# A change to a kernel

A Trainium2 kernel in raw Bass. Each change is traced through the code before it is run; then its result is given, and at the end why.

## The inputs

The reference program's inputs, by name, type and shape:

~~~text
x: float32 [1250, 512]
src: int32 [40000]
dst: int32 [40000]
edge_weight: float32 [40000]
L0_gnn_W_self: float32 [512, 512]
L0_gnn_W_neigh: float32 [512, 512]
L0_gnn_bias: float32 [512]
L0_gnn_gamma: float32 [512]
L0_gnn_beta: float32 [512]
L0_mix_Wq: float32 [512, 512]
L0_mix_bq: float32 [512]
L0_mix_Wk: float32 [512, 512]
L0_mix_bk: float32 [512]
L0_mix_Wv: float32 [512, 512]
L0_mix_bv: float32 [512]
L0_mix_Wo: float32 [512, 512]
L0_mix_bo: float32 [512]
L0_mix_W1: float32 [512, 256]
L0_mix_b1: float32 [256]
L0_mix_W2: float32 [256, 512]
L0_mix_b2: float32 [512]
L0_mix_g1: float32 [512]
L0_mix_be1: float32 [512]
L0_mix_g2: float32 [512]
L0_mix_be2: float32 [512]
L0_ffn_Wg: float32 [512, 16]
L0_ffn_bg: float32 [16]
L0_ffn_We: float32 [16, 512, 512]
L0_ffn_be: float32 [16, 512]
L1_gnn_W_conv: float32 [512, 128]
L1_gnn_b_conv: float32 [128]
L1_gnn_W_lin: float32 [128, 512]
L1_gnn_b_lin: float32 [512]
L1_mix_Wq: float32 [512, 512]
L1_mix_bq: float32 [512]
L1_mix_Wk: float32 [512, 512]
L1_mix_bk: float32 [512]
L1_mix_Wv: float32 [512, 512]
L1_mix_bv: float32 [512]
L1_mix_Wo: float32 [512, 512]
L1_mix_bo: float32 [512]
L1_mix_temperature: float32 [1]
L1_ffn_ln_g: float32 [512]
L1_ffn_ln_b: float32 [512]
L1_ffn_w_r: float32 [8, 512]
L1_ffn_b_r: float32 [8]
L1_ffn_W1: float32 [8, 512, 2048]
L1_ffn_b1: float32 [8, 2048]
L1_ffn_W2: float32 [8, 2048, 512]
L1_ffn_b2: float32 [8, 512]
~~~

## The kernel

This version passes the check below. Parts that the changes do not touch are left out, as marked.

~~~python
import math
from contextlib import ExitStack, contextmanager
import concourse.bass as bass
from concourse import mybir
ALU = mybir.AluOpType
ACT = mybir.ActivationFunctionType
F32 = mybir.dt.float32
F32R = mybir.dt.float32r
I32 = mybir.dt.int32
U32 = mybir.dt.uint32
BF16 = mybir.dt.bfloat16
AX_X = mybir.AxisListType.X
P = 128
D = 512
KD = D // P
NODES = 1250
NT = 125
T = NODES // NT
# ... lines 19 to 32 left out
PARTS = 3
ONE_HOT = T * BUCKET
CENTRE = ONE_HOT // 2
RING = 4
QUAD, DIGIT = 4, 6
# ... lines 38 to 41 left out
FULL = EDGES // P
REST = EDGES - FULL * P
DST = NB * BUCKET
BANKS = 4
# ... lines 46 to 60 left out
EXPERTS = 8
# ... lines 62 to 66 left out
class Steps:
    def __init__(self, engine, semaphore):
        self.engine, self.semaphore = engine, semaphore
        self.before, self.done, self.round, self.per_round = 0, 0, None, 0
    def count(self):
        if self.round is None:
            return self.before + self.done
        return self.round * self.per_round + (self.before + self.done)
    def step(self, instruction):
        instruction.then_inc(self.semaphore, 1)
        self.done += 1
    def settle(self):
        self.engine.wait_ge(self.semaphore, self.count())
    def link(self, instruction):
        self.step(instruction)
        self.settle()
    @contextmanager
    def rounds(self, n, per_round):
        self.before, self.done = self.before + self.done, 0
        with self.engine.Fori(0, n) as j:
            self.round, self.per_round = j, per_round
            yield j
            assert self.done == per_round, (self.done, per_round)
        self.before, self.done, self.round = self.before + n * per_round, 0, None
# ... lines 91 to 120 left out
def tile(a, t):
    return a[0:NT, t, :] if isinstance(t, int) else a[0:NT, bass.ds(t, 1), :].squeeze(1)
# ... lines 123 to 136 left out
    def sb(self, name, shape, dtype=F32):
        return self.stack.enter_context(self.nc.sbuf_tensor(self.prefix + name, shape, dtype))
# ... lines 139 to 153 left out
class Norm:
# ... lines 155 to 168 left out
    def variance(self, nc, steps, t=None):
        v = nc.vector
        mean, diff, var, std, rstd = (a[0:NT, :] if t is None else column(a, t)
                                      for a in (self.mean, self.diff, self.var, self.std, self.rstd))
        stats = self.stats[0:NT] if t is None else self.tile_stats(t)
        mean0, mean1, var0, var1 = ((stats[:, :, i] if t is None else stats[:, i:i + 1]) for i in (1, 4, 2, 5))
# ... lines 175 to 181 left out
        steps.engine.wait_ge(self.std_ready, 1 if t is None else t + 1)
# ... lines 183 to 187 left out
    def root(self, nc, act, t=None):
        act.wait_ge(self.var_ready, 1 if t is None else t + 1)
        std, var = (a[0:NT, :] if t is None else column(a, t) for a in (self.std, self.var))
        nc.scalar.activation(std, var, ACT.Sqrt).then_inc(self.std_ready, 1)
    def apply(self, nc, out, x, t):
        return nc.vector.tensor_scalar(out, x, column(self.mean, t), column(self.rstd, t),
                                       ALU.subtract, ALU.mult)
class Cut:
    def __init__(self, arena):
        self.arena, self.used = arena, 0
    def take(self, *shape):
        size = math.prod(shape)
        part = self.arena[:, self.used:self.used + size]
        self.used += size
        if len(shape) == 1:
            return part
        if len(shape) == 2:
            return part.rearrange("p (a b) -> p a b", a=shape[0])
        return part.rearrange("p (a b c) -> p a b c", a=shape[0], b=shape[1])
def twice(a):
    return a.unsqueeze(2).broadcast_to([a.shape[0], a.shape[1], 2])
class Positions:
    def __init__(self, nc, m, qkv, work, work2, turned, mixed_w, banks):
        cut = Cut(qkv[:].rearrange("p a t d -> p (a t d)"))
        self.hot = cut.take(NB * EP // 2).bitcast(BF16).rearrange("p (k n) -> p k n", k=BLOCKS)
        self.chosen = cut.take(BANKS, NB * BANK)
        self.same, self.from_own, self.from_bucket = (cut.take(CELL)[0:CELL] for _ in range(3))
        self.resume, self.upto, self.minus, self.prefix, self.over = (
            cut.take(QUARTERS, BLOCKS)[0:CELL] for _ in range(5))
        self.prefix_i = cut.take(QUARTERS, BLOCKS)[0:CELL].bitcast(I32)
        self.base_h = cut.take(QUARTERS * LOW)[0:CELL].bitcast(BF16).rearrange("p (q h k) -> p h q k", h=2, q=QUARTERS)
        self.base_rows = cut.take(QUARTERS * CELL // 2)[0:2 * LOW].bitcast(BF16)
        self.pick = cut.take(LOW // 2)[0:2 * LOW].bitcast(BF16)
        self.ident_h = cut.take(P // 2).bitcast(BF16)
        self.past = cut.take(QUARTERS, NG)[0:CELL]
        self.first_rows, self.first_row = cut.take(QUARTER)[0:CELL], cut.take(1)[0:CELL]
        self.part_h = cut.take(EP // 2).bitcast(BF16)
        self.groups, self.own_groups, self.groups_upto, self.last = (cut.take(QUARTERS)[0:CELL] for _ in range(4))
        self.groups_i = cut.take(QUARTERS)[0:CELL].bitcast(I32)
        self.table, self.end_row = cut.take(NG)[0:1], cut.take(QUARTERS, QUARTER)[0:1]
        self.quads = cut.take(NG // QUAD)[0:1]
        self.slots_i, self.words_i = cut.take(WORDS * WORD)[0:1].bitcast(I32), cut.take(WORDS)[0:1].bitcast(I32)
        self.numbers = cut.take(NG)[0:CELL]
        self.own_last = cut.take(QUARTERS, QUARTER)[0:CELL]
        assert cut.used <= 3 * T * D
        pieces = []
        for buffer in (work[:].rearrange("p u d -> p (u d)"), work2[:].rearrange("p u d -> p (u d)"),
                       turned[:].rearrange("p u k n -> p (u k n)")):
# ... lines 236 to 243 left out
        self.before, self.ones = m.sb("before_h", [P, P], BF16), m.sb("ones_h", [P, P], BF16)
# ... lines 245 to 255 left out
        names = ("padded dst_loaded loaded made filled zeroed hot_made counted cumulated negated totalled prefixed grouped offset "
                 "lasted past_made tabled base_made turned rowed picked placed taken slots_made chain")
        self.s = {n: m.sem("po_" + n) for n in names.split()}
    def load(self, sp, A, g):
        s = self.s
        for to, name, arrived in ((self.dst_i, "dst", s["dst_loaded"]), (self.src_i, "src", s["loaded"]),
                                  (self.weight, "edge_weight", s["loaded"])):
            sp.dma_start(to[:, 0:FULL], A[name][0:FULL * P].rearrange("(p e) -> p e", e=FULL)).then_inc(arrived, 16)
            if name == "dst":
                sp.wait_ge(s["padded"], 3)
            sp.dma_start(to[0:REST, FULL:FULL + 1], A[name][FULL * P:EDGES].rearrange("(p e) -> p e", e=1)).then_inc(arrived, 16)
# ... lines 267 to 309 left out
    def scatter(self, nc, pool, g):
        s = self.s
        pool.wait_ge(s["filled"], 16)
        for i, (n, first, last) in enumerate(UNITS):
            pool.wait_ge(s["slots_made"], i + 1)
            for e in range(n * SECTION + first * BANK, min(n * SECTION + last * BANK, FULL + 1)):
                rows = P if e < FULL else REST
                nc.gpsimd.indirect_dma_start(
                    g.sorted_edges, bass.IndirectOffsetOnAxis(ap=self.edge_slot[0:rows, e:e + 1], axis=0),
                    self.records[0:rows, e, :], None).then_inc(g.scattered, 16)
# ... lines 320 to 389 left out
        both = [CELL, QUARTERS, QUARTER]
# ... lines 391 to 432 left out
    def row_bases(self, nc, act):
        act.wait_ge(self.s["turned"], 1)
        nc.scalar.copy(self.base_rows, self.ps_base).then_inc(self.s["rowed"], 1)
    def count(self, pe, g):
# ... lines 437 to 460 left out
        last.then_inc(s["turned"], 1)
# ... lines 462 to 464 left out
        for i, (n, first, last) in enumerate(UNITS):
            if n > 1:
                pe.wait_ge(s["taken"], n)
            for j in range(first, last):
                bank = self.ps[0:P, n % 2, j, 0:NB * BANK]
                own = self.pick[:, n * BANKS + j:n * BANKS + j + 1]
                pe.matmul(bank, self.before[0:P, 0:P], self.hot[0:P, n * BANKS + j], start=True, stop=False)
                placed = pe.matmul(bank, own.broadcast_to([2 * LOW, P]), self.base_rows, start=False, stop=True)
# ... lines 473 to 480 left out
class Shared:
    def __init__(self, nc, stack):
        m = Memory(nc, stack)
        self.x, self.xn = None, m.sb("xn_rows", [P, T, D])
        self.ones, self.ident = m.sb("ones", [P, P]), m.sb("ident", [P, P])
        self.before, self.iota = m.sb("before", [P, P]), m.sb("iota", [P, ONE_HOT])
# ... lines 487 to 498 left out
        self.own = nc.dram_tensor("own", (NODES, D), F32).ap()
# ... lines 500 to 506 left out
def flow_attention(nc, A, g, arena):
    with ExitStack() as stack:
        m = Memory(nc, stack, "fa_")
        beta = m.sb("beta", [P, D])
        cut = Cut(arena)
        qkv = cut.take(3, T, D)
        q, k, v_ = (qkv[:, i] for i in range(3))
        work, work2, wo, w1, w2, mixed_w = (cut.take(*shape) for shape in (
            (2, D), (2, D), (KD, D), (KD, 2 * P), (2, D), (KD, D)))
        kv_t, k_sum, q_sum, b2 = cut.take(KD, P), cut.take(D), cut.take(D), cut.take(D)
# ... lines 517 to 527 stand in the diff
        sink, source = m.sb("sink", [P, T, HEADS]), m.sb("source", [P, T, HEADS])
        to_sink, to_source = m.sb("to_sink", [P, T, HEADS]), m.sb("to_source", [P, T, HEADS])
        share, e_sum = m.sb("share", [P, T, HEADS]), m.sb("e_sum", [P, HEADS])
        n1, n2, n3 = Norm(m, "n1"), Norm(m, "n2"), Norm(m, "n3")
        banks = m.psum("banks", [P, 8, D])
        ps_t = banks[:, 0:2, :]
        ps_a, ps_b, ps_c, ps_k, ps_q = (banks[:, i, :] for i in range(2, 7))
        ps_e = banks[:, 7, 0:HEADS]
        positions = Positions(nc, m, qkv, work, work2, turned, mixed_w, banks[:])
        lift = m.sb("lift", [P, T])
        names = ("weights lifted normed in_ready turned_out turned_ready q_done k_done v_done q_out k_out v_out q_ready k_ready "
# ... lines 539 to 541 left out
                 "tabled d_in d_turned d_ready d_done d_out f_in f_turned f_ready h_done h_ready f_done f_out chain")
# ... lines 543 to 545 left out
        late_turned, late_bank = k[:, 0:2, 0:KD * NT], banks[:, 7, 0:KD * NT]
        late_outputs = (ps_k, ps_q)
        def out(ps, t_rows=NT):
            return ps[0:NT, :]
        @block.sync
        def _(sp):
# ... lines 552 to 558 stand in the diff
            load_matrix(sp, w1, A["L0_mix_W1"], s["weights"])
            load_matrix(sp, w2, A["L0_mix_W2"], s["weights"])
            sp.dma_start(b1[:], A["L0_mix_b1"].rearrange("(k p) -> p k", p=P), allow_slow_non_contiguous=True).then_inc(s["weights"], 16)
            sp.wait_ge(s["weights"], 16 * 17)
            sp.wait_ge(g.x_loaded, 32)
            sp.wait_ge(s["v_done"], T + 2)
# ... lines 565 to 567 left out
            load_row(sp, rows["bq"], A["L0_gnn_bias"], s["late_weights"])
# ... lines 569 to 573 left out
            for t in range(T):
                for i, to in enumerate((g.neighbour, g.own)):
                    sp.wait_ge(s["side_copied"], 2 * t + i + 1)
                    for cut in ROW_CUTS:
                        sp.dma_start(to[tile_rows(cut, t)], side_out[cut, 2 * (t % 2) + i, :]).then_inc(s[f"side_stored{t % 2}"], 16)
# ... lines 579 to 589 left out
        def _(dve):
# ... lines 591 to 605 left out
            positions.ranks(nc, dve, c, [len(UNITS) - 1])
            for t in range(T):
                dve.wait_ge(s["normed"], t + 1)
                c.step(v.bn_stats(tile(n2.stats, t), tile(g.xn, t)))
            c.settle()
            n2.variance(nc, c)
# ... lines 612 to 620 stand in the diff
            def add_to_sums(t):
                for name, of, total in (("q", q, q_sum), ("k", k, k_sum)):
                    dve.wait_ge(s[name + "_ready"], t + 1)
                    if t > 1:
                        dve.wait_ge(s[name + "_summed"], t - 1)
                    v.tensor_tensor(total[r, :], tile(of, 0) if t == 1 else total[r, :], tile(of, t),
# ... lines 627 to 630 left out
            v.tensor_tensor(b2, b2, beta[:], ALU.add).then_inc(s["tabled"], 1)
            dve.wait_ge(s["tabled"], 1)
            for t in range(T):
# ... lines 634 to 641 left out
                add_bias("v", ps_c, v_, t)
            def softened(ps):
                c.step(v.tensor_scalar(ps[r, :], ps[r, :], FLOW_EPS, None, ALU.add))
            def dots(sink_to, source_to):
                with c.rounds(T // 2, 8) as j:
                    for u in range(2):
                        t = j * 2 + u
                        for buf, a, b_, to in ((work, q, ps_k, sink_to), (work2, k, ps_q, source_to)):
                            c.step(v.scalar_tensor_tensor(buf[r, u, :], tile(a, t), FLOW_EPS, b_[r, :], ALU.add, ALU.mult))
                    c.settle()
                    for u in range(2):
                        t = j * 2 + u
                        for buf, to in ((work, sink_to), (work2, source_to)):
                            c.step(v.reduce_sum(tile(to, t), heads(buf[r, u, :]), AX_X))
# ... lines 656 to 668 left out
            with c.rounds(T // 2, 0) as j:
                for u in range(2):
                    t = j * 2 + u
                    dve.wait_ge(s["scaled_used"], t + 1)
                    v.tensor_tensor(heads(work[r, u, :]), heads(tile(q, t)), over_head(tile(sink, t)),
# ... lines 674 to 685 left out
            with c.rounds(T // 2, 0) as j:
                for u in range(2):
                    t = j * 2 + u
                    dve.wait_ge(s["w_used"], t + 1)
                    v.tensor_tensor(heads(work[r, u, :]), heads(tile(v_, t)), over_head(tile(share, t)),
# ... lines 691 to 700 left out
            def scale_q(t, u):
                dve.wait_ge(s["d_turned"], t + 1)
                v.tensor_tensor(heads(work[r, u, :]), heads(tile(q, t)), over_head(tile(sink, t)),
                                ALU.mult).then_inc(s["d_in"], 1)
            def attended(t, u):
                dve.wait_ge(s["d_done"], t + 3)
                c.link(v.tensor_tensor(work2[r, u, :], out((ps_b, ps_c)[u]), rows["bo"][r, :], ALU.add))
                v.tensor_tensor(tile(v_, t), work2[r, u, :], tile(g.xn, t), ALU.add).then_inc(s["d_out"], 1)
                dve.wait_ge(s["d_out"], t + 2)
                c.step(v.bn_stats(n3.tile_stats(t), tile(v_, t)))
            scale_q(0, 0)
            scale_q(1, 1)
            for t in range(T):
                if t + 2 < T:
                    scale_q(t + 2, t % 2)
                attended(t, t % 2)
            c.settle()
# ... lines 718 to 735 stand in the diff
            c.settle()
        @block.scalar
        def _(act):
            positions.row_bases(nc, act)
            n1.root(nc, act)
            for t in range(T):
                act.wait_ge(s["lifted"], 1)
# ... lines 743 to 754 stand in the diff
                    nc.scalar.activation(tile(to, t), tile(to, t), ACT.Sigmoid).then_inc(s[name + "_ready"], 1)
            a = Steps(act, s["allocated"])
            staggered(a, 0, evacuate, sigmoids, nothing)
            def side(t):
                u = t % 2
                act.wait_ge(s["side_turned"], t + 1)
                act.wait_ge(s["v_done"], T + 2)
                nc.scalar.copy(turned[:, u].rearrange("p k n -> p (k n)"), ps_t[:, u, 0:KD * NT]).then_inc(s["side_ready"], 1)
                if t >= 2:
                    act.wait_ge(s[f"side_stored{u}"], 64 * (t // 2))
                for i, ps in enumerate((ps_a, ps_b)):
                    act.wait_ge(s["side_done"], 2 * t + i + 1)
                    nc.scalar.copy(side_out[0:NT, 2 * u + i, :], ps[0:NT, :]).then_inc(s["side_copied"], 1)
# ... lines 768 to 772 left out
            for i in range(KD):
                act.wait_ge(s["mix_done"], i + 1)
                nc.scalar.copy(mixed_w[:, i, :], (ps_b, ps_c)[i % 2]).then_inc(s["mix_out"], 1)
            def late_side(t, part):
                if part == "turn":
                    act.wait_ge(s["side_turned"], t + 1)
                    act.wait_ge(s["side_done"], 2 * t - 2)
                    nc.scalar.copy(late_turned[:, t % 2, :], late_bank).then_inc(s["side_ready"], 1)
# ... lines 781 to 784 left out
                nc.scalar.copy(side_out[0:NT, 2 * (t % 2) + part, :], late_outputs[part][0:NT, :]).then_inc(s["side_copied"], 1)
            def copy_d(t):
                copy_turned(s["d_turned"], s["d_ready"], s["d_done"], t, t % 2)
            copy_d(0)
            for t in range(T):
                if t + 1 < T:
                    copy_d(t + 1)
                for part in SIDE_IN_ATTEND.get(t, ()):
                    late_side(*part)
            n3.root(nc, act)
# ... lines 795 to 801 stand in the diff
                nc.scalar.activation(hidden[:, u, 0, :], ps_a[:, 0:NT], ACT.Gelu, bias=b1[:, 0:1]).then_inc(s["h_ready"], 1)
                nc.scalar.activation(hidden[:, u, 1, :], ps_b[:, 0:NT], ACT.Gelu, bias=b1[:, 1:2]).then_inc(s["h_ready"], 1)
            evacuate_ff(0, 0)
            for t in range(T):
                gelu(t, t % 2)
                if t + 1 < T:
                    evacuate_ff(t + 1, (t + 1) % 2)
                for part in SIDE_IN_FF.get(t, ()):
                    late_side(*part)
        @block.tensor
        def _(pe):
            for n in ("turned_out", "v_done", "scaled_used", "w_used", "d_turned", "d_done", "f_turned", "h_done", "f_done"):
                pe.sem_inc(s[n], 2)
            pe.sem_inc(s["q_out"], 1)
            pe.sem_inc(s["k_out"], 1)
            pe.sem_inc(s["v_out"], 1)
# ... lines 818 to 821 left out
            pe.wait_ge(s["weights"], 16 * 17)
            b = Steps(pe, s["allocated"])
            ones = g.ones[0:NT, :]
            def turn(ready, done, source):
                def f(t, u):
                    pe.wait_ge(ready, t + 1)
                    for i in range(KD):
                        last = pe.transpose(ps_t[:, u, i * NT:(i + 1) * NT], source[0:NT, u, i * P:(i + 1) * P],
                                            g.ident[0:NT, 0:NT])
                    last.then_inc(done, 1)
                return f
            def linear(ps, u, weight):
                for i in range(KD):
                    last = pe.matmul(ps[0:NT, :], turned[:, u, i, :], weight[:, i, :], start=(i == 0), stop=(i == KD - 1))
                return last
            def project(t, u):
                pe.wait_ge(s["turned_ready"], t + 1)
# ... lines 839 to 843 left out
            turn_in = turn(s["in_ready"], s["turned_out"], work)
# ... lines 845 to 853 left out
            def side(t):
# ... lines 855 to 859 left out
                for i in range(KD):
                    last = pe.transpose(ps_t[:, u, i * NT:(i + 1) * NT], g.xn[0:NT, t, i * P:(i + 1) * P],
# ... lines 862 to 864 left out
                for n, (ps, weight) in enumerate(((ps_a, w["Wq"]), (ps_b, w["Wk"]))):
                    if t:
                        pe.wait_ge(s["side_copied"], 2 * t - 1 + n)
                    for i in range(KD):
                        last = pe.matmul(ps[0:NT, :], turned[:, u, i, :], weight[:, i, :], start=(i == 0),
                                         stop=(n == 0 and i == KD - 1))
                    if n == 1:
                        last = pe.matmul(ps[0:NT, :], g.ones[0:1, 0:NT], rows["bq"][0:1, :], start=False, stop=True)
# ... lines 873 to 875 left out
            def add_scaled(t, u):
                pe.wait_ge(s["scaled_ready"], t * 2 + 2)
                pe.matmul(ps_q, ones, work[0:NT, u, :], start=is_tile(t, 0), stop=is_tile(t, T - 1))
# ... lines 879 to 887 left out
            def products(t, u):
                pe.wait_ge(s["w_ready"], t + 1)
                pe.matmul(ps_e, ones, tile(share, t), start=is_tile(t, 0), stop=is_tile(t, T - 1))
                for i in range(KD):
                    last = pe.matmul(ps_a[:, i * P:(i + 1) * P], work[0:NT, u, i * P:(i + 1) * P],
# ... lines 893 to 911 left out
            def late_side(t, part):
                if part == "turn":
                    pe.wait_ge(s["side_ready"], t)
                    for i in range(KD):
                        last = pe.transpose(late_bank[:, i * NT:(i + 1) * NT], g.xn[0:NT, t, i * P:(i + 1) * P], g.ident[0:NT, 0:NT])
# ... lines 917 to 924 left out
                if part == 1:
                    last = pe.matmul(ps[0:NT, :], g.ones[0:1, 0:NT], rows["bq"][0:1, :], start=False, stop=True)
                last.then_inc(s["side_done"], 1)
            turn_d = turn(s["d_in"], s["d_turned"], work)
            turn_d(0, 0)
            for t in range(T):
                if t + 1 < T:
                    turn_d(t + 1, (t + 1) % 2)
                attend(t, t % 2)
                for part in SIDE_IN_ATTEND.get(t, ()):
                    late_side(*part)
            for part in SIDE_BEHIND_ATTEND:
# ... lines 937 to 943 stand in the diff
                        last = pe.matmul(ps[:, 0:NT], w1[:, i, half * P:(half + 1) * P], turned[:, u, i, :],
                                         start=(i == 0), stop=(i == KD - 1))
                last.then_inc(s["h_done"], 1)
            def ff_down(t, u):
                pe.wait_ge(s["h_ready"], t * 2 + 4)
                pe.wait_ge(s["f_out"], t + 1)
# ... lines 950 to 952 left out
            turn_f = turn(s["f_in"], s["f_turned"], work)
# ... lines 954 to 964 left out
def adjacency(nc, A, g, x, arena):
    BUFS, GATED = 3, 6
    with ExitStack() as stack:
        m = Memory(nc, stack, "ad_")
        edges = m.sb("edges", [P, SLOTS_PER_P, FIELDS])
        to = m.sb("to", [P, BUFS, QUAD, ONE_HOT], BF16)
# ... lines 971 to 973 left out
        weights = totals[:, 0]
        loaded, numbered, marked, made, used, freed, allowed, moved, looped, arrived = (m.sem(n) for n in (
            "loaded", "numbered", "marked", "made", "used", "freed", "allowed", "moved", "looped", "arrived"))
# ... lines 977 to 989 left out
        def _(sp):
# ... lines 991 to 1000 left out
            for cut in ROW_CUTS:
                sp.dma_start(g.xn[cut], g.neighbour.rearrange("(t p) d -> p t d", p=NT)[cut]).then_inc(arrived, 16)
# ... lines 1003 to 1009 left out
        def _(pool):
            nc.gpsimd.memset(row[:, :, 0, :, MARKED:], 1.0).then_inc(numbered, 1)
            for b in range(T):
                pool.wait_ge(moved, ((b + 1) * NT - 1) // BUCKET + 1)
                own = weights[0:NT, b, b * NT:(b + 1) * NT]
                nc.gpsimd.tensor_tensor(own, own, g.ident[0:NT, 0:NT], ALU.add).then_inc(looped, 1)
            pool.wait_ge(looped, T)
        @block.vector
        def _(dve):
# ... lines 1019 to 1021 left out
            for j in range(NG // QUAD):
# ... lines 1023 to 1025 left out
                if j >= BUFS:
                    dve.wait_ge(used, (j - BUFS + 1) * QUAD + 1)
                rows = [row[:, u, n].rearrange("p t (n c) -> p t n c", c=2) for n in range(1 + PARTS)]
                v.tensor_tensor(rows[0][:, :, 0:MARKED // 2], pairs(g.rows_h[:, 0:MARKED], MARKED), field(j, 0, MARKED), ALU.is_equal).then_inc(marked, 1)
                v.tensor_tensor(to[:, u].rearrange("p t (n c) -> p t n c", c=2), pairs(g.columns_h, ONE_HOT), field(j, 1, ONE_HOT),
                                ALU.is_equal).then_inc(marked, 1)
                dve.wait_ge(marked, 2 * j + 1)
                for n in range(PARTS):
                    last = v.tensor_tensor(rows[1 + n], rows[0], field(j, 2 + n, P), ALU.mult)
                last.then_inc(made, 1)
        @block.scalar
        def _(act):
            zero = g.iota[:, 0:ONE_HOT].unsqueeze(1).broadcast_to([P, 2, ONE_HOT])
            def clear(slot):
                nc.scalar.activation(ps[:, slot, :, 0:ONE_HOT], zero, ACT.Copy, scale=0.0).then_inc(freed, 1)
            for b in range(RING):
                clear((b + 1) % RING)
            for b in range(NB):
                if b + 1 < NB:
                    end = act.value_load(g.bucket_end[0:1, b:b + 1], min_val=1, max_val=NG + 1)
                    act.wait_ge(used, end)
                else:
                    act.wait_ge(used, NG + 1)
                act.wait_ge(freed, b + 1)
                nc.scalar.copy(totals[:, :, :, b * BUCKET:(b + 1) * BUCKET],
# ... lines 1051 to 1056 left out
        def _(pe):
            pe.sem_inc(used, 1)
            def product(j, u, slot):
# ... lines 1060 to 1064 left out
                pe.matmul(ps_c, row[:, at, 0, u, :], to[:, at, u, :], start=False, stop=False, skip_group_check=True)
                if u == 0:
                    pe.wait_ge(made, j + 1)
                for n in range(PARTS):
                    last = pe.matmul(ps_w, row[:, at, 1 + n, u, :], to[:, at, u, :], start=False, stop=False, skip_group_check=True)
                last.then_inc(used, 1)
            def load_word(i):
                return pe.value_load(g.slot_words[0:1, i:i + 1], min_val=0, max_val=(1 << QUAD * DIGIT) - 1)
            ahead = load_word(0)
            for j in range(NG // QUAD):
                if j % WORD == 0:
                    word = ahead
                for u in range(QUAD):
# ... lines 1078 to 1083 stand in the diff
class Experts:
    def __init__(self, nc, A, stack, arena):
        m = Memory(nc, stack, "ex_")
        self.up, self.down = A["L1_ffn_W1"], A["L1_ffn_W2"]
        self.weights = arena
        self.b1, self.turned = m.sb("b1", [P, EXPERTS * FT]), m.sb("turned", [P, KD, P])
# ... lines 1090 to 1094 left out
    def load(self, sp, e, u):
        up, down = (w[e] if isinstance(e, int) else w[bass.ds(e, 1)].squeeze(0) for w in (self.up, self.down))
        at = 2 * u * HALF
        sp.dma_start(self.weights[:, at:at + HALF].rearrange("p (k f) -> p k f", k=KD),
                     up.rearrange("(k p) f -> p k f", p=P)).then_inc(self.loaded[u, "up"], 16)
        sp.dma_start(self.weights[:, at + HALF:at + 2 * HALF].rearrange("p (f d) -> p f d", f=FT),
# ... lines 1101 to 1110 left out
class Scalars:
    def __init__(self, m, name):
        self.stats, self.both = m.sb(name + "_stats", [P, 2, 6]), m.sb(name + "_both", [P, T, 2])
# ... lines 1114 to 1134 left out
    def take(self, v, c, x, t):
        self.moments(v, c, x, t)
        self.one_root(v, c, t)
# ... lines 1138 to 1151 left out
def scatter_rows(nc, g, choices):
    for i in choices:
        n, t = divmod(i, T)
        nc.gpsimd.indirect_dma_start(
            g.slot_rows, bass.IndirectOffsetOnAxis(ap=g.slots[0:NT, n, t:t + 1], axis=0),
            g.xn[0:NT, t, :], None).then_inc(g.rows_scattered, 16)
def turned_in(nc, out, turned, x):
    for k in range(KD):
        last = nc.scalar.activation(out[:, k, :], turned[:, k, :], ACT.Identity, bias=x.ln_b[:, k:k + 1], scale=x.ln_g[:, k:k + 1])
    return last
def nodes(nc, A, g, x, arena, weights, counts, h):
    with ExitStack() as stack:
# ... lines 1164 to 1176 left out
        bq, bk, bv, b_lin, bo = (at(early + (18 + i) * D, D) for i in range(5))
# ... lines 1178 to 1188 left out
        normed, turned = m.sb("normed", [P, 2, D]), m.sb("turned", [P, 2, KD * NT])
        qw, kw, both = m.sb("qw", [P, 2, D]), m.sb("kw", [P, 2, D]), m.sb("both", [P, D])
        scaled, turned_row, b1_rows, conv_spread = kw, qw, both[:, 0:P], both[:, P:2 * P]
        be = x.turned[:].rearrange("p k n -> p (k n)")
# ... lines 1193 to 1202 left out
        qk, q_sum, k_sum, sink, alloc, comp, scale, tmp = small
# ... lines 1204 to 1212 left out
        whole, shift = m.sb("whole", [P, T]), m.sb("shift", [P, T])
        banks = m.psum("banks", [P, 8, D])
        names = ("own_first own_in lin_in qkv_in rest_in tail_in rows_out parts_in of_tile_made degrees product_done taken "
                 "ec_ready column_summed ec_normed turned_out moved_out gate_done logits scored shifted_ready chosen fetched odds_ready gate_ready "
                 "spread_ready row_done row_ready y_done y_taken ln_ready pooled q_done k_done v_done conv_done q_out k_out v_out conv_out "
# ... lines 1218 to 1228 left out
        def _(sp):
# ... lines 1230 to 1233 left out
            own = g.own.rearrange("(t p) d -> p t d", p=NT)
            for name, tiles in (("own_first", slice(0, FIRST_T)), ("own_in", slice(FIRST_T, T))):
                for cut in ROW_CUTS:
                    sp.dma_start(g.x[cut, tiles], own[cut, tiles]).then_inc(s[name], 16)
# ... lines 1238 to 1243 left out
            for buffer, name in ((b_lin, "gnn_b_lin"), (bo, "mix_bo")):
# ... lines 1245 to 1249 left out
            for buffer, name in ((bq, "mix_bq"), (bk, "mix_bk"), (bv, "mix_bv")):
# ... lines 1251 to 1257 left out
            for buffer, name in ((x.ln_g, "ln_g"), (x.ln_b, "ln_b")):
                sp.dma_start(buffer[:], A["L1_ffn_" + name].rearrange("(k p) -> p k", p=P),
                             allow_slow_non_contiguous=True).then_inc(s["rest_in"], 16)
# ... lines 1261 to 1277 left out
        def _(act):
            def evacuate(key, to, bank):
                n = TURN[key]
                act.wait_ge(s["turned_out"], n + 1)
                nc.scalar.copy(to, bank).then_inc(s["moved_out"], 1)
            evacuate(("gate_w", 0), gate_t, turn_bank(("gate_w", 0))[:, 0:KD * EXPERTS_0].rearrange("p (k e) -> p k e", k=KD))
            def ec_normal(t):
                act.wait_ge(s["ec_ready"], t + 1)
                if t >= 2:
                    act.wait_ge(s["turned_out"], TURN["gate", t - 2] + 1)
                nc.scalar.activation(normed[r, t % 2, :], tile(g.x, t), ACT.Identity, bias=column(n1.lift, t),
                                     scale=n1.rstd(t)).then_inc(s["ec_normed"], 1)
            def gate_sums(t):
                act.wait_ge(s["turned_out"], TURN["gate", t] + 1)
# ... lines 1292 to 1305 left out
            for i, span in enumerate(spans):
                nc.scalar.copy(agg_t[:, span], banks[:, 1 + i, 0:span.stop - span.start]).then_inc(s["dinv_moved"], 1)
# ... lines 1308 to 1311 left out
            for t in range(T):
                if t >= 2:
                    act.wait_ge(s["conv_done"], t - 1)
                evacuate(("ln", t), turned[:, t % 2, :], turn_bank(("ln", t))[:, 0:KD * NT])
# ... lines 1316 to 1319 left out
            def value_out(t):
                if t >= 2:
                    act.wait_ge(s["out_done"], t - 1)
                evacuate(("value", t), turned[:, t % 2, :], turn_bank(("value", t))[:, 0:KD * NT])
            def row_out(t):
                if t >= 2:
                    act.wait_ge(s["logits_done"], t - 1)
                act.wait_ge(s["turned_out"], TURN["row", t] + 1)
                turned_in(nc, turned_row[:, t % 2, 0:KD * NT].rearrange("p (k n) -> p k n", k=KD),
                          turn_bank(("row", t))[:, 0:KD * NT].rearrange("p (k n) -> p k n", k=KD), x).then_inc(s["moved_out"], 1)
            def lift(t):
                act.wait_ge(s["h_ready"], t + 1)
                nc.scalar.activation(tile(g.xn, t), tile(g.x, t), ACT.Identity, bias=column(shift, t),
                                     scale=n1.second(t)).then_inc(s["rows_made"], 1)
                nc.scalar.activation(tile(g.x, t), tile(g.x, t), ACT.Identity, bias=column(n1.lift, t),
                                     scale=column(whole, t)).then_inc(s["lifted"], 1)
# ... lines 1336 to 1346 left out
            turned_in(nc, x.turned, banks[:, 3, :].rearrange("p (k n) -> p k n", k=KD), x)
        @block.vector
        def _(dve):
# ... lines 1350 to 1365 left out
            def combine(t):
# ... lines 1367 to 1370 left out
                n1.take(v, c, tile(g.x, t), t)
                c.link(v.scalar_tensor_tensor(tile(g.x, t), tile(g.x, t), n1.mean(t), gamma[r], ALU.subtract, ALU.mult))
                c.link(v.scalar_tensor_tensor(tile(g.x, t), tile(g.x, t), n1.rstd(t), tile(h, t), ALU.mult, ALU.add))
                n1.take(v, c, tile(g.x, t), t)
# ... lines 1375 to 1395 left out
            c.link(v.tensor_tensor(b_lin, b_lin, bo, ALU.add))
# ... lines 1397 to 1405 left out
            def after_expert(t):
# ... lines 1407 to 1410 left out
                n1.take(v, c, tile(g.x, t), t)
                if t >= 2:
                    dve.wait_ge(s["turned_out"], TURN["ln", t - 2] + 1)
# ... lines 1414 to 1416 left out
            def add_biases(t):
                for name, bank, bias, to in (("q", 1, bq, qw[r, t % 2, :]), ("k", 2, bk, kw[r, t % 2, :]),
                                             ("v", 3, bv, tile(g.xn, t))):
                    dve.wait_ge(s[name + "_done"], t + 1)
                    v.tensor_tensor(to, banks[r, bank, :], bias[r], ALU.add).then_inc(s[name + "_out"], 1)
# ... lines 1422 to 1449 left out
            for ours, theirs, to in ((q_sum, k_sum, alloc), (k_sum, q_sum, comp)):
                c.link(v.scalar_tensor_tensor(tmp[r], theirs[r], eps, qk[r], ALU.mult, ALU.add))
                c.link(v.tensor_tensor(tmp[r], tmp[r], sink[r], ALU.mult))
                c.link(v.scalar_tensor_tensor(to[r], ours[r], eps, tmp[r], ALU.mult, ALU.add))
                c.link(v.tensor_scalar(to[r], to[r], DH * eps * eps + eps, None, ALU.add))
# ... lines 1455 to 1460 left out
            c.link(v.scalar_tensor_tensor(scale[r], comp[r], float(D), qk[r], ALU.mult, ALU.mult))
            c.link(v.tensor_tensor(scale[r], scale[r], sink[r], ALU.mult))
            c.link(v.tensor_tensor(scale[r], scale[r], alloc[r], ALU.mult))
            def value(t):
                if t >= 2:
                    dve.wait_ge(s["turned_out"], TURN["value", t - 2] + 1)
                v.tensor_tensor(heads(scaled[r, t % 2, :]), heads(tile(g.xn, t)), over_head(tile(scale, t)),
                                ALU.mult).then_inc(s["value_ready"], 1)
            def out(t):
# ... lines 1470 to 1476 left out
                c.link(v.tensor_scalar(column(shift, t), n1.mean(t), -1.0, n1.second(t), ALU.mult, ALU.mult))
# ... lines 1478 to 1546 left out
            own = [gate_of[n][r, :] for n in range(2)]
            c.link(v.tensor_scalar(own[0], odds[r, :], 1.0, None, ALU.add))
            c.link(v.reciprocal(own[0], own[0]))
            c.link(v.tensor_tensor(own[1], odds[r, :], own[0], ALU.mult))
            for n in range(2):
                c.step(v.tensor_tensor(chosen_slot[0][r, :], first_low[r, :], own[n], ALU.mult))
                c.link(v.scalar_tensor_tensor(chosen_slot[1][r, :], first_low[r, :], -1.0, own[1 - n], ALU.add, ALU.mult))
                c.link(v.tensor_tensor(g.gates[r, n, :], chosen_slot[0][r, :], chosen_slot[1][r, :], ALU.subtract))
        @block.tensor
        def _(pe):
# ... lines 1557 to 1563 left out
            def turn_tile(key, rows):
                bank = ring(key)
                for k in range(KD):
                    last = pe.transpose(bank[:, k * NT:(k + 1) * NT], rows[:, k * P:(k + 1) * P], g.ident[r, r])
                last.then_inc(s["turned_out"], 1)
# ... lines 1569 to 1574 left out
            def product(t):
                if t >= 3:
                    pe.wait_ge(s["taken"], t - 2)
                for b in range(T):
                    last = pe.matmul(banks[r, t % 3, :], counts[r, b, t * NT:(t + 1) * NT], g.xn[r, b, :],
# ... lines 1580 to 1591 left out
            for t in range(T):
# ... lines 1593 to 1595 left out
                if t == 2:
# ... lines 1597 to 1600 left out
                    last.then_inc(s["turned_out"], 1)
# ... lines 1602 to 1615 left out
            pe.transpose(ring(("b1", 0))[:, 0:P], b1_rows, g.ident[:]).then_inc(s["turned_out"], 1)
# ... lines 1617 to 1633 left out
            def project(t):
                arrived(("ln", t))
                for name, bank, matrix in (("q", 1, wq), ("k", 2, wk), ("v", 3, wv), ("conv", 6, w_conv)):
# ... lines 1637 to 1644 left out
                    for k in range(KD):
                        last = pe.matmul(banks[r, bank, 0:GCN] if name == "conv" else banks[r, bank, :],
                                         turned[:, t % 2, k * NT:(k + 1) * NT], matrix[:, k, :], start=(k == 0), stop=(k == KD - 1))
# ... lines 1648 to 1711 left out
def expert_tiles(nc, A, g, x):
    with ExitStack() as stack:
        m = Memory(nc, stack, "et_")
        turned, hidden_t = x.turned, m.sb("hidden_t", [P, FT, P])
        rows_in, y = m.sb("rows_in", [P, D]), m.sb("y", [P, D])
        b2, marks = m.sb("b2", [P, EXPERTS, D]), m.sb("marks", [P, T, P])
        turned_marks = hidden_t[:].rearrange("p f n -> p (f n)")[:, 0:T * NT]
        ps_t, ps_y = m.psum("ps_t", [P, D]), m.psum("ps_y", [P, D])
# ... lines 1720 to 1759 left out
        def _(pool):
# ... lines 1761 to 1778 left out
            for t in range(T):
# ... lines 1780 to 1783 left out
                nc.gpsimd.tensor_tensor(g.x[0:NT, t, :], g.x[0:NT, t, :], g.xn[0:NT, t, :], ALU.add).then_inc(s["low_added"], 1)
# ... lines 1785 to 1792 left out
            for t in range(T):
                pool.wait_ge(s["high_scaled"], t + 1)
                nc.gpsimd.tensor_tensor(g.x[0:NT, t, :], g.x[0:NT, t, :], g.xn[0:NT, t, :], ALU.add).then_inc(s["high_added"], 1)
            pool.wait_ge(s["high_added"], T)
        @block.vector
        def _(dve):
            def move_turned(t):
                dve.wait_ge(s["rows_turned"], t + 1)
                for k in range(KD):
                    last = nc.vector.tensor_scalar(turned[:, k, :], ps_t[:, k * P:(k + 1) * P], x.ln_g[:, k:k + 1], x.ln_b[:, k:k + 1],
                                                   ALU.mult, ALU.add)
                last.then_inc(s["rows_ready"], 1)
# ... lines 1805 to 1809 left out
            with used_tiles(dve) as t:
# ... lines 1811 to 1814 left out
                nc.vector.tensor_tensor(y[:], ps_y[:], b2[:, bass.ds(e, 1), :].squeeze(1), ALU.add).then_inc(s["y_out"], 1)
# ... lines 1816 to 1821 left out
        def _(act):
# ... lines 1823 to 1838 left out
            for t in range(T):
                act.wait_ge(g.gathered[t], 16)
                nc.scalar.activation(g.xn[0:NT, t, :], g.xn[0:NT, t, :], ACT.Copy,
                                     scale=g.gates[0:NT, 1, t:t + 1]).then_inc(s["high_scaled"], 1)
            act.wait_ge(s["tiles_done"], last_end(act) + 1)
            for n, first in enumerate(range(0, T, KD)):
                act.wait_ge(s["marks_turned"], n + 1)
                size = min(KD, T - first) * NT
                nc.scalar.copy(turned_marks[:, first * NT:first * NT + size], mark_bank(n)[:, 0:size]).then_inc(s["marks_ready"], 1)
# ... lines 1848 to 1902 left out
def program(nc, A):
    with ExitStack() as stack:
        g = Shared(nc, stack)
        arena = Memory(nc, stack).sb("arena", [P, 2 * 2 * HALF])
        weights, counts = (arena[:, i * T * DST:(i + 1) * T * DST].rearrange("p (t n) -> p t n", t=T) for i in range(2))
        rows = arena[:, 2 * T * DST:2 * T * DST + T * D].rearrange("p (t d) -> p t d", t=T)
# ... lines 1909 to 1926 left out
    arrays, A = {}, {}
# ... lines 1928 to 1933 left out
        A[name] = nc.dram_tensor(name, a.shape, _mybir.dt.from_np(a.dtype), kind="ExternalInput").ap()
# ... lines 1935 to 1938 left out
~~~

## The check

Each version is built for the chip and then run in the instruction-level simulator with its race detector on. The run must end, and the outputs must be finite and agree with the reference within bounds. A version can fail by a data race, a semaphore race, a deadlock, NaN or inf, wrong values, a read of memory that it has not written, or a refusal by the build. The simulator fills memory that was never written with NaN and refuses most reads of bytes that still belong to an earlier tile.

## Change 1, to the kernel above

~~~diff
--- before.py
+++ after.py
@@ -517,11 +517,11 @@
         assert cut.used <= 2 * T * DST
         w = {n: m.sb(n, [P, KD, D]) for n in ("Wq", "Wk", "Wv")}
         w["Wo"] = wo
-        rows = {n: m.sb(n, [P, D]) for n in ("bq", "bk", "bv", "be1")}
+        rows = {n: m.sb(n, [P, D]) for n in ("bq", "bk", "bv")}
         rows["b2"] = b2
         after = Cut(arena[:, 2 * T * DST + T * D:])
-        for n in ("bo", "g1", "g2", "be2"):
-            rows[n] = after.take(D)
+        rows["bo"] = after.take(D)
+        scale_1, shift_1, scale_2, shift_2 = (m.sb(n, [P, KD]) for n in ("g1", "be1", "g2", "be2"))
         b1 = m.sb("b1", [P, 2])
         turned = m.sb("turned", [P, 2, KD, NT])
         hidden = m.sb("hidden", [P, 2, 2, NT])
@@ -552,7 +552,9 @@
             positions.load(sp, A, g)
             for n in ("Wq", "Wk", "Wv"):
                 load_matrix(sp, w[n], A["L0_mix_" + n], s["weights"])
-            for n in ("g1", "be1", "bq", "bk", "bv", "g2", "be2", "bo", "b2"):
+            for n, to in (("g1", scale_1), ("be1", shift_1), ("g2", scale_2), ("be2", shift_2)):
+                sp.dma_start(to[:], A["L0_mix_" + n].rearrange("(k p) -> p k", p=P), allow_slow_non_contiguous=True).then_inc(s["weights"], 16)
+            for n in ("bq", "bk", "bv", "bo", "b2"):
                 load_row(sp, rows[n], A["L0_mix_" + n], s["weights"])
             load_row(sp, beta, A["L0_gnn_beta"], s["weights"])
             load_matrix(sp, w["Wo"], A["L0_mix_Wo"], s["weights"])
@@ -612,9 +614,7 @@
             dve.wait_ge(s["weights"], 16 * 17)
             def prepare(t, u):
                 dve.wait_ge(s["turned_out"], t + 1)
-                c.link(n2.apply(nc, work[r, u, :], tile(g.xn, t), t))
-                c.link(v.tensor_tensor(work[r, u, :], work[r, u, :], rows["g1"][r, :], ALU.mult))
-                v.tensor_tensor(work[r, u, :], work[r, u, :], rows["be1"][r, :], ALU.add).then_inc(s["in_ready"], 1)
+                n2.apply(nc, work[r, u, :], tile(g.xn, t), t).then_inc(s["in_ready"], 1)
             def add_bias(name, ps, to, t):
                 dve.wait_ge(s[name + "_done"], t + (3 if name == "v" else 1))
                 v.tensor_tensor(tile(to, t), out(ps), rows["b" + name][r, :], ALU.add).then_inc(s[name + "_out"], 1)
@@ -718,18 +718,27 @@
             n3.variance(nc, c)
             def prepare_ff(t, u):
                 dve.wait_ge(s["f_turned"], t + 1)
-                c.link(n3.apply(nc, work[r, u, :], tile(v_, t), t))
-                c.link(v.tensor_tensor(work[r, u, :], work[r, u, :], rows["g2"][r, :], ALU.mult))
-                v.tensor_tensor(work[r, u, :], work[r, u, :], rows["be2"][r, :], ALU.add).then_inc(s["f_in"], 1)
+                n3.apply(nc, work[r, u, :], tile(v_, t), t).then_inc(s["f_in"], 1)
+            def move_half(t, u):
+                dve.wait_ge(s["f_turned"], t + 3)
+                dve.wait_ge(s["h_done"], t + 1)
+                for k in range(len(HALF_K), KD):
+                    last = v.tensor_scalar(turned[:, u, k, :], ps_t[:, u, k * NT:(k + 1) * NT], scale_2[:, k:k + 1], shift_2[:, k:k + 1],
+                                           ALU.mult, ALU.add)
+                last.then_inc(s["f_ready"], 1)
             def add_up(t, u):
                 c.link(v.tensor_tensor(work2[r, u, :], tile(v_, t), rows["b2"][r, :], ALU.add))
                 dve.wait_ge(s["f_done"], t + 3)
                 v.tensor_tensor(work2[r, u, :], work2[r, u, :], ps_c[r, :], ALU.add).then_inc(s["f_out"], 1)
                 dve.wait_ge(s["f_out"], t + 2)
                 c.step(v.tensor_tensor(tile(g.x, t), tile(g.x, t), work2[r, u, :], ALU.add))
-            for t in range(3):
+            for t in range(2):
                 prepare_ff(t, t % 2)
-            for t in range(T):
+            move_half(0, 0)
+            prepare_ff(2, 0)
+            for t in range(T):
+                if t + 1 < T:
+                    move_half(t + 1, (t + 1) % 2)
                 if t + 3 < T:
                     prepare_ff(t + 3, (t + 1) % 2)
                 add_up(t, t % 2)
@@ -743,12 +752,19 @@
                 nc.scalar.activation(tile(g.xn, t), tile(g.x, t), ACT.Identity, bias=column(lift, t),
                                      scale=column(n1.rstd, t)).then_inc(s["normed"], 1)
             n2.root(nc, act)
-            def copy_turned(done, ready, used, t, u):
+            act.wait_ge(s["weights"], 16 * 17)
+            def copy_turned(done, ready, used, t, u, scale=None, shift=None, own=None):
                 act.wait_ge(done, t + 3)
                 act.wait_ge(used, t + 1)
-                nc.scalar.copy(turned[:, u].rearrange("p k n -> p (k n)"), ps_t[:, u, 0:KD * NT]).then_inc(ready, 1)
+                if scale is None:
+                    nc.scalar.copy(turned[:, u].rearrange("p k n -> p (k n)"), ps_t[:, u, 0:KD * NT]).then_inc(ready, 1)
+                    return
+                for k in range(KD) if own is None else own:
+                    last = nc.scalar.activation(turned[:, u, k, :], ps_t[:, u, k * NT:(k + 1) * NT], ACT.Identity,
+                                                bias=shift[:, k:k + 1], scale=scale[:, k:k + 1])
+                last.then_inc(ready, 1)
             def evacuate(t, u):
-                copy_turned(s["turned_out"], s["turned_ready"], s["v_done"], t, u)
+                copy_turned(s["turned_out"], s["turned_ready"], s["v_done"], t, u, scale_1, shift_1)
             def sigmoids(t, u):
                 for name, to in (("q", q), ("k", k)):
                     act.wait_ge(s[name + "_out"], t + 2)
@@ -795,7 +811,7 @@
             for part in SIDE_BEHIND_ATTEND:
                 late_side(*part)
             def evacuate_ff(t, u):
-                copy_turned(s["f_turned"], s["f_ready"], s["h_done"], t, u)
+                copy_turned(s["f_turned"], s["f_ready"], s["h_done"], t, u, scale_2, shift_2, HALF_K)
             def gelu(t, u):
                 act.wait_ge(s["h_done"], t + 3)
                 act.wait_ge(s["f_done"], t + 1)
@@ -937,7 +953,7 @@
                 late_side(*part)
             pe.wait_ge(s["d_out"], T + 1)
             def ff_up(t, u):
-                pe.wait_ge(s["f_ready"], t + 1)
+                pe.wait_ge(s["f_ready"], 2 * (t + 1))
                 pe.wait_ge(s["h_ready"], t * 2 + 2)
                 for half, ps in enumerate((ps_a, ps_b)):
                     for i in range(KD):
@@ -1078,6 +1094,7 @@
                     if j % WORD == 1 and u == 1 and j // WORD + 1 < WORDS:
                         ahead = load_word(j // WORD + 1)
                     product(j, u, pe.snap((word >> (u * DIGIT + j % WORD * SLOT)) & (RING - 1)))
+HALF_K = (0, 1)
 FT = DFF // P
 FC = DFF // D
 HALF = KD * DFF
~~~

### Trace

1. The hunks, in diff order.
 - Allocation: rows `g1`, `be1`, `g2`, `be2` become four `m.sb(n, [P, KD])` tiles; `bo` alone comes from `after`.
 - sync: four strided `[P, KD]` loads and five row loads on `weights`.
 - `prepare`: gamma and beta are dropped; `work[u]` gets the normalised rows and `in_ready` +1.
 - Vector ff part: `prepare_ff` is likewise reduced. The new `move_half` reads `ps_t[:, u]` for k=2,3, writes `turned[:, u]` and adds to `f_ready`. The loop order changes.
 - Scalar: new `weights` wait; `copy_turned` gains scale and shift.
 - `evacuate` passes scale_1, shift_1; `evacuate_ff` passes scale_2, shift_2, `HALF_K`.
 - tensor: `ff_up` waits `f_ready` at `2 * (t + 1)`.
 - `HALF_K = (0, 1)` at module level.

2. Does the `weights` total still hold at 16*17? Before, nine rows were loaded in this loop. Now four columns plus five rows make nine DMAs of 16 each, so the total is unchanged. Scalar waits `16 * 17` before its first use of scale_1. Vector has its own wait at the same value before `move_half`. The loaded bytes precede every read.

3. Is the moved affine the same arithmetic? `rearrange("(k p) -> p k")` puts feature k*128+p at [p, k]. The transpose of `source[..., i*P:(i+1)*P]` puts feature i*128+p on partition p at columns i*125..i*125+124. `Identity` with `scale[:, k:k+1]`, `bias[:, k:k+1]` gives gamma*x+beta, and the vector form uses `ALU.mult, ALU.add` with the same scalars. The Trainium skill's ScalarE page gives func(scale*in+bias), so the values match. Outputs are `[128, 125]`, the shape of `turned[:, u, k, :]`. The `[P,1]` operands are legal.

4. Are `rows["g1"]` and the like still read anywhere printed? The uses in `prepare` and `prepare_ff` are gone, and the sync loop names only the five rows left. `HALF_K` is a module name resolved when the function runs, so its late definition does no harm. SBUF falls: one 2 KiB row goes, four 16-byte columns come. Closed.

5. Removed links in `prepare`: two `c.link` calls waited on the chain between ops on the same `work[u]`. Only one op remains, so there is no read-after-write left to guard. Slot reuse is still held by `turned_out >= t + 1`, which with the initial 2 means turn t-2 is finished. `work[u]` is safe. The same holds for `prepare_ff` with `f_turned`.

6. Vector ff order: prepare_ff(0), prepare_ff(1), move_half(0,0), prepare_ff(2,0); then t=0: move_half(1,1), prepare_ff(3,1), add_up(0). Middle, t=4: move_half(5,1), prepare_ff(7,1), add_up(4). Last, t=9: only add_up(9). Is there a deadlock? move_half(5) waits `f_turned >= 8` and `h_done >= 6`. The latter is the initial 2 plus ff_up 0..3, which need no later vector step: halves 0..3 are already moved. add_up(3) precedes it and needs f_done from ff_down(3); that follows ff_up(3), whose halves are moved too. No cycle appears in the printed lines; the tensor loop itself is in lines left out.

7. Overwriting `turned[:, u]`: move_half(t) waits `h_done >= t + 1`, i.e. ff_up(t-2), the previous reader of slot t%2. For t=0 and 1 the earlier reader is attend; `pe.wait_ge(s["d_out"], T + 1)` and the vector `d_done` waits up to t+3=12 in `attended` place attend(9) before it. This access closes.

8. Can the summed semaphore `f_ready` be met by the wrong pair of increments? Scalar adds one per tile from `evacuate_ff`, vector one per tile from `move_half`. ff_up(0) wants 2, intended as scalar(0)+vector(0). Vector's move_half(0) waits `f_turned >= 3` and `h_done >= 1`, then adds 1. Vector's move_half(1) waits `f_turned >= 4` and `h_done >= 2`. The start value from `pe.sem_inc(s[n], 2)` already meets the second. The first needs turn_f(1), which depends on prepare_ff(1), already issued. Nothing in vector's stream waits directly for scalar's evacuate_ff(0). So, if the left-out tensor order lets turn_f(1) go before ff_up(0), vector alone could bring `f_ready` to 2 while scalar has not written k=0,1 of `turned[:, 0]`.

9. Does the tensor order prevent this? The ff loop is in lines left out; if turn_f(1) came after ff_up(0), the wait at 4 would close it. The printed attend loop issues turn_d(t+1) before attend(t), and the two-slot `ps_t` with two tiles prepared in advance has the same shape. Scalar cannot run ahead: `gelu(0)` waits `h_done >= 3` before evacuate_ff(1). Vector could only if the left-out order puts turn_f(5) before ff_up(4): at a middle tile t=4, scalar 4 halves plus vector 6 halves (0..5) give 10 = 2*(4+1), with move_half(5) needing `f_turned >= 8` and `h_done >= 6`, the latter ff_up(3). At t=9 vector has only ten halves and scalar nine, total 19, so the last wait of 20 is exact. Any ambiguity could span only tiles 0 to 8.

10. Also, scalar's k=0,1 and vector's k=2,3 lie in one bank: `ps_t[:, u]` is bank u, columns 0..249 and 250..499. Both readers start on `f_turned >= t + 3` with nothing between them. The Trainium skill's PSUM page says two engines reading the same bank and quadrant together collide, ScalarE with VectorE reads included. Whether the check flags two reads is not settled by the code; on the chip it is a fault.

11. Weighing: weights, layout, slot reuse and space close. Two possible faults remain. Unless the left-out tensor order prevents it, the `f_ready` wait can be satisfied by two vector increments in place of one from each engine, with a following stale read of `turned`; that is the form of a semaphore race. The bank sharing is a possible bank conflict and the chief alternative. The forecast is a failure, reported first as a semaphore race on `f_ready`.

Verdict before the run: it fails with a semaphore race (chance of passing: 12 in 100).

### Result

The version failed with a data race.

~~~text
PsumBankConflict: PSUM bank conflict (core 0): DVE READ(fa_banks) and the earlier Activation READ(fa_banks) both use PSUM bank 0, partitions 0-31, and nothing orders them: the earlier instruction is Activation instruction #119 and engine DVE is only synchronized with Activation instructions through #115.
Prior Instruction I-2358 : ACT Activation wait:S[fa_h_done]>=1 out=[dt.float32@fa_turned_set:[[1000, 128], [1, 125]]] in=[dt.float32@fa_banks_set:[[4096, 128], [1, 125]], dt.float32@fa_be2_set:[[4, 128], [1, 1]], dt.float32@fa_g2_set:[[4, 128], [1, 1]], 0] func=ActivationFunctionType.Identity 
Current Instruction I-1991 : DVE TensorScalarPtr wait:S[fa_h_done]>=1 out=[dt.float32@fa_turned_set+250:[[1000, 128], [1, 125]]] in=[dt.float32@fa_banks_set+250:[[4096, 128], [1, 125]], dt.float32@fa_g2_set+2:[[4, 128], [1, 1]], dt.float32@fa_be2_set+2:[[4, 128], [1, 1]]] op0=AluOpType.mult reverse0=False op1=AluOpType.add reverse1=False apply_transpose=False is_tensor_scalar_addr=False is_scalar_tensor_tensor=False is_tensor_tensor_scan=False negate_second_output=False 
~~~

## Trying a fix

Step 10 found it: I-2358 is `evacuate_ff(0, 0)`, I-1991 is `move_half(0, 0)` at offset 250, k=2, both in bank 0; both wait `fa_h_done` >= 1. Vector must follow scalar's half; waiting on `f_ready` at `2 * t + 1` also settles step 8's count.

~~~diff
--- before.py
+++ after.py
@@ -723,4 +723,5 @@
                 dve.wait_ge(s["f_turned"], t + 3)
                 dve.wait_ge(s["h_done"], t + 1)
+                dve.wait_ge(s["f_ready"], 2 * t + 1)
                 for k in range(len(HALF_K), KD):
                     last = v.tensor_scalar(turned[:, u, k, :], ps_t[:, u, k * NT:(k + 1) * NT], scale_2[:, k:k + 1], shift_2[:, k:k + 1],
~~~

The increments now alternate: scalar(t), vector(t), then `ff_up(t)`, whose `h_done` releases `gelu(t)` and scalar(t+1). Thus `2 * t + 1` and `2 * (t + 1)` each count exact halves, and the bank reads are ordered. `move_half(t + 1)` now needs `gelu(t)`, whose `f_done` needs at most `add_up(t - 3)`, already issued. The left-out tensor order remains the deadlock risk, likely small. Chance of passing: 88 in 100.

The patched version passed the check.

The pass confirms that the bank reads are now ordered; the patched version was not run on a chip. The added wait cures the fault and keeps the split, giving up the overlap of the two halves' reads. Vector's half of tile t + 1 now also follows `gelu(t)`, because scalar runs `gelu(t)` before its own half of that tile. That it also settles step 8's count follows from the printed waits; no run tested that alone. The try says that vector must follow scalar's half; the rule asks only for an order, in either direction.

## Why change 1 failed

The deciding rule, on the Trainium skill's PSUM page, is one bank and one quadrant for two engines, reads against reads included; disjoint columns do not help. Before the change scalar alone copied `ps_t[:, u, 0:KD * NT]`, so no second reader needed ordering. A chip would be harmed if the reads overlap: the page reports `PSUM_COLLISION`, status 1004, and mostly wrong data for colliding readers.

The trace in hindsight. Step 10 found the failing pair. It then wrote "Whether the check flags two reads is not settled by the code", and step 11 demoted it to "a possible bank conflict" and wrongly forecast a semaphore race on `f_ready` as the first report. The check's data-race class and the PSUM page, which includes reads against reads, already supported treating it as a fault. The two waits are the same for both engines from tile 0, so the order is missing on every schedule, and the conflict comes at the bank reads, before `ff_up(0)` depends on `f_ready`.

Steps 8 and 9 rest on a tensor loop that is left out. As far as the printed waits go, two vector increments could meet `ff_up(0)`'s wait for 2; if that loop issues `turn_f(1)` after `ff_up(0)`, they cannot. In the patched version the two engines' increments alternate, and each increment that a wait does not count is ordered after that wait. Step 9's count for the last tile holds: without scalar's tenth increment the total is 19, so the wait of 20 needs all twenty.

To carry over. When a change lets two engines access one PSUM tile, as in an evacuation split between scalar and vector, compute the bank and quadrant of each access; where both are shared, look for an order between the two engines, direct or through a third. Waits of both on a common tensor count do not order them, and disjoint columns do not remove the need.
